# A change to a kernel

A Trainium2 kernel in raw Bass. Each change is traced through the code before it is run; then its result is given, and at the end why.

## The inputs

From the reference program:

~~~python
kernel_name = 'mk_conv_seq_d2_conv_nchw96_d1e003'
~~~

The reference program's inputs, by name, type and shape:

~~~text
x: float32 [16, 96, 64, 64]
L0_conv_fc1_w: float32 [96, 96]
L0_conv_fc1_b: float32 [96]
L0_conv_fc1_s: float32 [96]
L0_conv_fc1_t: float32 [96]
L0_conv_ew: float32 [192, 192]
L0_conv_eb: float32 [192]
L0_conv_es: float32 [192]
L0_conv_et: float32 [192]
L0_conv_fc2_w: float32 [96, 192]
L0_conv_fc2_b: float32 [96]
L0_conv_fc2_s: float32 [96]
L0_conv_fc2_t: float32 [96]
L1_conv_w1: float32 [576, 96]
L1_conv_g1: float32 [576]
L1_conv_b1: float32 [576]
L1_conv_m1: float32 [576]
L1_conv_v1: float32 [576]
L1_conv_wd: float32 [576, 1, 3, 3]
L1_conv_gd: float32 [576]
L1_conv_bd: float32 [576]
L1_conv_md: float32 [576]
L1_conv_vd: float32 [576]
L1_conv_w2: float32 [96, 576]
L1_conv_g2: float32 [96]
L1_conv_b2: float32 [96]
L1_conv_m2: float32 [96]
L1_conv_v2: float32 [96]
~~~

## The kernel

This version passes the check below. Parts that the changes do not touch are left out, as marked.

~~~python
import concourse.bass as bass
from concourse import mybir
from contextlib import ExitStack
B, C, H, W = 16, 96, 64, 64
WS = 8
NODES = WS * WS
O = 2 * C
KN = 8
HID = 576
FULL, HALF = HID // 128, HID % 128
PAIRS = (H // WS) * (W // WS) // 2
CHUNKS = H // WS
PPC = PAIRS // CHUNKS
CW = WS * W
STRIP = 16
STRIPS = H // STRIP
SLOTS = PAIRS // STRIPS
TAPS = 9
PADW = W + 2
ONE128 = 128
NPAIRS, NSTRIPS = B * PAIRS, B * STRIPS
def valid(v, n):
    return not isinstance(v, int) or 0 <= v < n
def misc_jobs(b, p):
    t, i = p // SLOTS, p % SLOTS
    jobs = []
    half = p // 16
    bi = b + half
    c0 = 4 if half == 0 else 0
    q = p % 16
    if valid(bi, B):
        if 1 <= q <= 4:
            jobs.append(("fc1", bi, c0 + q - 1))
        if 2 <= q <= 5:
            jobs.append(("ssq", bi, c0 + q - 2))
        if 9 <= q <= 12:
            jobs.append(("inv", bi, c0 + q - 9))
    if p % 4 == 1:
        bc, c = (b, (p - 5) // 4) if p >= 5 else (b - 1, CHUNKS - 1)
        if valid(bc, B):
            jobs.append(("fc2", bc, c))
    s = STRIPS * b + t - 2
    if valid(s, NSTRIPS) and i <= FULL:
        jobs += [("w1", s, i, m) for m in range(3 if i < FULL else 2)]
    if valid(s - 1, NSTRIPS) and i >= 4:
        jobs.append(("w2", s - 1, i - 4))
    return jobs
def part_of(jobs, part):
    return [k for k in range(len(jobs)) if k * 4 // len(jobs) == part]
def jobs_in(b, upto=PAIRS):
    return sum(len(misc_jobs(b, p)) for p in range(16 if b < 0 else 0, upto))
PER_IMAGE = jobs_in(1)
BEFORE = {-1: 0, 0: jobs_in(-1)}
# ... lines 54 to 57 left out
def jobs_before(b):
    return BEFORE[b] if isinstance(b, int) else BEFORE[1] + (b - 1) * PER_IMAGE
def job_at(b, p, kind, which):
    n = 0
    for pp in range(16 if isinstance(b, int) and b < 0 else 0, PAIRS):
        for j in misc_jobs(b, pp):
            n += 1
            if pp == p and j[0] == kind and j[-1] == which and (kind != "w1" or j[2] == p % SLOTS):
                return jobs_before(b) + n
    raise AssertionError((b, p, kind, which))
def bank_of(b, p, k):
    if not isinstance(b, int):
        b = 1
    return (jobs_before(b) + jobs_in(b, p) + k) % 2
def when(b, p, ago):
    p -= ago
    return (b, p) if p >= 0 else (b - 1, p + PAIRS)
def taps_of(i):
    first = [(g, k) for k in range(1, TAPS) for g in (0, 1)]
    second = [(g, k) for k in range(1, TAPS) for g in (2, 3, 4)]
    mine = {2: first[0:5], 3: first[5:10], 4: first[10:16],
            5: second[0:5], 6: second[5:10], 7: second[10:15]}.get(i, [])
    previous = {0: second[15:20], 1: second[20:24]}.get(i, [])
    return mine, previous
def tap_number(s, g, k):
    k -= 1
    return s * 5 * (TAPS - 1) + (2 * k + g if g < 2 else 2 * (TAPS - 1) + 3 * k + g - 2) + 1
def due(count):
    return not isinstance(count, int) or count > 0
def build(nc, x, p97, p128, rows97, consts, consts128, consts16, out):
    f32, f16, u32 = mybir.dt.float32, mybir.dt.float16, mybir.dt.uint32
    ALU, ACT, AX = mybir.AluOpType, mybir.ActivationFunctionType, mybir.AxisListType
    ctx = ExitStack()
    with ctx:
        def sb(name, shape, dt=f32):
            return ctx.enter_context(nc.sbuf_tensor(name, shape, dt))
        def pb(name, shape):
            return ctx.enter_context(nc.psum_tensor(name, shape, f32))
        def sem(name):
            return ctx.enter_context(nc.semaphore(name))
# ... lines 98 to 108 left out
        scd, shd = sb("scd", [128, 5]), sb("shd", [128, 5])
# ... lines 110 to 113 left out
        def col97(k):
            return w97[0:C, k:k + 1]
# ... lines 116 to 120 left out
        wd = w128[:, 8 * C:8 * C + 45].rearrange("p (g k) -> p g k", g=5)
# ... lines 122 to 131 left out
        LK = c16[0:32, 256:256 + KN * 128].rearrange("p (k m) -> p k m", k=KN)
# ... lines 133 to 137 left out
        ssq = sb("ssq", [128, 4 * PPC])
        clamped = sb("clamped", [128, 4 * PPC])
        inv = sb("inv", [128, 4 * PPC])
# ... lines 141 to 143 left out
        top8 = sb("top8", [128, 2, 8])
        idx = sb("idx", [128, 2, 8], u32)
        feat = sb("feat", [128, 2, 2, 2 * KN], f16)
        featT = sb("featT", [32, 2, NODES], f16)
        VU = sb("VU", [128, 2, 2, O])
        MV = sb("MV", [128, 2, 2, KN + 1, NODES])
# ... lines 150 to 155 left out
        hpad = sb("hpad", [128, 5, STRIP + 2, PADW])
        acc = sb("acc", [128, 2, 5, STRIP * W])
        res = sb("res", [C, 2, CW])
        pmisc = [pb(f"pmisc{k}", [128, 512]) for k in range(2)]
        pscore = pb("pscore", [128, 512])
# ... lines 161 to 169 left out
        store_done = [sem(f"store_done{k}") for k in range(2)]
        misc_ready, misc_evac = sem("misc_ready"), sem("misc_evac")
        ysq_ready, pool_step, inv_ready, diag_ready, xn_ready = (sem(n) for n in (
            "ysq_ready", "pool_step", "inv_ready", "diag_ready", "xn_ready"))
        score_ready, top8_ready, idx_ready, a_ready, feat_ready = (sem(n) for n in (
            "score_ready", "top8_ready", "idx_ready", "a_ready", "feat_ready"))
# ... lines 176 to 179 left out
        sp_passed, pool_passed, dve_passed = sem("sp_passed"), sem("pool_passed"), sem("dve_passed")
        hid_ready, tap0_done, tap_done, relu_done = (sem(n) for n in (
            "hid_ready", "tap0_done", "tap_done", "relu_done"))
        block = ctx.enter_context(nc.Block())
        def image_loop(eng, image, tail):
            image(-1, 16, PAIRS)
            image(0, 0, PAIRS)
            with eng.Fori(1, B - 1) as b:
                image(b, 0, PAIRS)
            image(B - 1, 0, PAIRS)
            image(B, 0, tail)
        @block.sync
        def _(sp):
            sp.dma_start(w97[:, :], p97).then_inc(param_load, 16)
            sp.dma_start(w128[:, :], p128).then_inc(param_load, 16)
            sp.dma_start(r97[:, :], rows97).then_inc(param_load, 16)
            sp.dma_start(cst[:, :], consts).then_inc(param_load, 16)
            sp.dma_start(eye128[:, :], consts128).then_inc(param_load, 16)
            sp.dma_start(c16f[:, :], consts16).then_inc(param_load, 16)
            xv = x.rearrange("b c row col -> b c (row col)")
            ov = out.rearrange("b c row col -> b c (row col)")
            def load_half(b, h):
                sp.dma_start(xin[:, h, :], xv[b, :, h * 4 * CW:(h + 1) * 4 * CW]).then_inc(xin_load[h], 16)
            def load_res(b, c):
                sp.dma_start(xres[:, c % 4, :], xv[b, :, c * CW:(c + 1) * CW]).then_inc(xres_load[c % 4], 16)
            load_half(0, 0)
            load_half(0, 1)
            def image(b, p0, p1):
                for p in range(p0, p1):
                    t, i = p // SLOTS, p % SLOTS
                    if p in (1, 6) and valid(b, B) and valid(b + 1, B):
                        h = p // 6
                        if due(count := CHUNKS * b + 4 * h + 4):
                            sp.wait_ge(ysq_ready, count)
                        sp.sem_inc(sp_passed, 1)
                        load_half(b + 1, h)
                    if isinstance(b, int) and b == -1 and p >= 28:
                        load_res(0, p - 28)
                    if p % 4 == 2:
                        bc, c = (b, (p - 6) // 4) if p >= 6 else (b - 1, CHUNKS - 1)
                        bl, cl = (bc, c + 4) if c < 4 else (bc + 1, c - 4)
                        if valid(bc, B) and valid(bl, B):
                            fb, fp = when(b, p, 1)
                            sp.wait_ge(misc_evac, job_at(fb, fp, "fc2", c))
                            sp.sem_inc(sp_passed, 1)
                            load_res(bl, cl)
                    for s, cc, at in ((STRIPS * b + t - 3, 0, 6), (STRIPS * b + t - 4, 1, 0)):
                        if i == at and valid(s, NSTRIPS):
                            fb, fp = when(b, p, 1)
                            sp.wait_ge(misc_evac, job_at(fb, fp, "w2", 2 * cc + 1))
                            sp.sem_inc(sp_passed, 1)
                            tt = (t - 3 if cc == 0 else t - 4) % STRIPS
                            bb = b - 1 if (t - 3 - cc) < 0 else b
                            c = 2 * tt + cc
                            sp.dma_start(ov[bb, :, c * CW:(c + 1) * CW], res[:, cc, :]).then_inc(store_done[cc], 16)
            image_loop(sp, image, TAIL)
            for k in range(2):
                sp.wait_ge(store_done[k], 16 * NSTRIPS)
        @block.gpsimd
        def _(pool):
            pool.wait_ge(consts_ready, 1)
            def inverse_norms(b, p, bi, h):
                n = 2 * bi + h
                fb, fp = when(b, p, 2)
                if due(count := job_at(fb, fp, "ssq", 4 * h + 3)):
                    pool.wait_ge(misc_evac, count)
                if due(count := 4 * n):
                    pool.wait_ge(diag_ready, count)
                pool.sem_inc(pool_passed, 1)
                nc.gpsimd.tensor_scalar(clamped[:, :], ssq[:, :], 1e-24, None, ALU.max).then_inc(pool_step, 1)
                pool.wait_ge(pool_step, 3 * n + 1)
                nc.gpsimd.tensor_tensor(inv[:, :], clamped[:, :], expo[:, 0:1].to_broadcast([128, 4 * PPC]),
                                        ALU.pow).then_inc(pool_step, 1)
                pool.wait_ge(pool_step, 3 * n + 2)
                nc.gpsimd.tensor_tensor(sqn[:, :], ssq[:, :], inv[:, :], ALU.mult).then_inc(pool_step, 1)
                pool.wait_ge(pool_step, 3 * n + 3)
                if due(count := 4 * n):
                    pool.wait_ge(xn_ready, count)
                pool.sem_inc(pool_passed, 1)
                nc.gpsimd.tensor_scalar(onesq[:, :, C], sqn[:, :], -0.5, None, ALU.mult).then_inc(inv_ready, 1)
            def image(b, p0, p1):
                for p in range(p0, p1):
                    if p % 16 == 7:
                        h = 1 if p == 7 else 0
                        bi = b if h else b + 1
                        if valid(bi, B):
                            inverse_norms(b, p, bi, h)
            image_loop(pool, image, TAIL)
        @block.tensor
        def _(pe):
            def shared_job(b, p, k, job):
                n = jobs_before(b) + jobs_in(b if isinstance(b, int) else 1, p) + k
                if due(count := n - 1):
                    pe.wait_ge(misc_evac, count)
                ps = pmisc[bank_of(b, p, k)]
                kind = job[0]
# ... lines 276 to 296 left out
                elif kind == "fc2":
# ... lines 298 to 307 left out
                    pe.wait_ge(xres_load[c % 4], 16 * (2 * bc + c // 4 + 1))
                    last = nc.tensor.matmul(ps[0:C, :].rearrange("p (win row col) -> p win row col", win=WS, row=WS),
                                            eye128[0:C, 0:C],
                                            xres[:, c % 4, :].rearrange("p (row win col) -> p win row col", row=WS,
                                                                        win=WS), start=False, stop=True)
                elif kind == "w1":
                    s, gr, m = job[1:]
                    t = (p // SLOTS - 2) % STRIPS
                    if gr == 0 and m == 0:
                        c = min(2 * t + 2, CHUNKS - 1)
                        fb, fp = when(b, p, 3 if c % 2 == 0 else 7)
                        pe.wait_ge(misc_evac, job_at(fb, fp, "fc2", c))
                    top = STRIP * t - 1
                    if gr < FULL:
                        r0, r1 = 6 * m, 6 * m + 6
                        lo, hi = max(top + r0, 0), min(top + r1, H)
# ... lines 324 to 326 left out
                    else:
                        for u in range(2):
                            first = top + 8 * u + 5 * m
                            lo, hi = max(first, 0), min(first + 5, H)
                            o = (lo - first) * W
                            last = nc.tensor.matmul(ps[64 * u:64 * u + 64, o:o + (hi - lo) * W],
                                                    w1T[:, FULL * 128:HID], x1[:, lo:hi, :], start=True, stop=True)
                else:
                    s, q = job[1:]
                    par = (p // SLOTS - 3) % 2
                    if q == 0:
                        if due(count := 5 * (s + 1)):
                            pe.wait_ge(relu_done, count)
                    for gr in range(FULL):
                        nc.tensor.matmul(ps[0:C, 0:4 * W], w2T[:, gr, :], acc[:, par, gr, q * 4 * W:(q + 1) * 4 * W],
                                         start=(gr == 0), stop=False)
                    u = 64 * (q // 2)
                    nc.tensor.matmul(ps[0:C, 0:4 * W], w2T[u:u + 64, FULL, :],
                                     acc[u:u + 64, par, FULL, (q % 2) * 4 * W:(q % 2 + 1) * 4 * W],
                                     start=False, stop=False)
                    row = STRIP * ((p // SLOTS - 3) % STRIPS) + 4 * q
                    last = nc.tensor.matmul(ps[0:C, 0:4 * W], eye128[0:C, 0:C], x1[:, row:row + 4, :],
                                            start=False, stop=True)
                last.then_inc(misc_ready, 1)
            def pair(p):
                p %= PAIRS
                return p // PPC, (p % PPC) * 128
            def scores(b, P, p):
# ... lines 355 to 360 left out
                S = pscore[:, 0:NODES]
# ... lines 362 to 368 left out
            def feature_transpose(P, p):
                if due(count := P + 1):
                    pe.wait_ge(feat_ready, count)
                if due(count := P - 2):
                    pe.wait_ge(self_gelu, count)
                if due(count := P):
                    pe.wait_ge(featT_evac, count)
                nc.tensor.matmul(pself[0:32, 256:320], feat[:, p % 2].rearrange("p f n -> p (f n)"), I2,
                                 start=True, stop=True).then_inc(featT_ready, 1)
            def expand(P, p):
                if due(count := P + 1):
                    pe.wait_ge(featT_evac, count)
                if due(count := P):
                    pe.wait_ge(onehot_ready, count)
                for k in range(KN):
                    last = nc.tensor.matmul(pone[:, k, :], LK[:, k, :], featT[:, p % 2, :], start=True, stop=True)
                last.then_inc(onehot_in, 1)
            def values(P, p):
                c, o = pair(p)
                if due(count := P):
                    pe.wait_ge(vu_evac, count)
                nc.tensor.matmul(pvu[:, 0:O], y[:, c, o:o + 128], wVU[:, 0, :], start=True, stop=True)
                for w in range(2):
                    last = nc.tensor.matmul(pvu[64 * (1 - w):64 * (1 - w) + 64, O:2 * O],
                                            y[:, c, o + 64 * w:o + 64 * w + 64], wVU[:, 1, :], start=True, stop=True)
                last.then_inc(vu_ready, 1)
            def gather(P, p, part):
                n = 3 * P + part
                if due(count := n - 1):
# ... lines 398 to 408 left out
            def gather_self(P, p):
                r = p % 2
                pe.wait_ge(featT_evac, P + 3 if not isinstance(P, int) else min(P + 3, NPAIRS))
                for w in range(2):
                    nc.tensor.matmul(pself[:, 64 * w:64 * w + 64], VU[:, r, w, 0:ONE128], MV[:, r, w, KN, :],
                                     start=True, stop=True)
                for w in range(2):
                    last = nc.tensor.matmul(pself[64 * w:64 * w + 64, 128:192], VU[:, r, w, ONE128:O],
                                            MV[:, r, w, KN, :], start=True, stop=True)
                last.then_inc(self_ready, 1)
            pe.wait_ge(consts_ready, 1)
            def image(b, p0, p1):
                for p in range(p0, p1):
                    P = PAIRS * b + p
                    jobs = misc_jobs(b, p)
                    if valid(P, NPAIRS):
                        if due(count := P + 1):
                            pe.wait_ge(onehot_ready, count)
                        if due(count := P + 1):
                            pe.wait_ge(vu_evac, count)
                        gather(P, p, 0)
                    if valid(P + 2, NPAIRS):
                        feature_transpose(P + 2, p + 2)
                    if valid(P + 3, NPAIRS):
                        scores(b, P + 3, p + 3)
                    if valid(P + 1, NPAIRS):
                        expand(P + 1, p + 1)
                    for k in part_of(jobs, 0):
                        shared_job(b, p, k, jobs[k])
                    if valid(P, NPAIRS):
                        gather(P, p, 1)
                    for k in part_of(jobs, 1):
                        shared_job(b, p, k, jobs[k])
                    if valid(P + 1, NPAIRS):
                        values(P + 1, p + 1)
                    if valid(P, NPAIRS):
                        gather(P, p, 2)
                    for k in part_of(jobs, 2):
                        shared_job(b, p, k, jobs[k])
                    if valid(P, NPAIRS):
                        gather_self(P, p)
                    for k in part_of(jobs, 3):
                        shared_job(b, p, k, jobs[k])
            image_loop(pe, image, TAIL)
        @block.scalar
        def _(act):
            def shared_evac(b, p, k, job):
                n = jobs_before(b) + jobs_in(b if isinstance(b, int) else 1, p) + k
                ps = pmisc[bank_of(b, p, k)]
                kind = job[0]
                act.wait_ge(misc_ready, n + 1)
                if kind == "fc1":
                    bi, c = job[1:]
                    if due(count := PAIRS * (bi - 1) + PPC * (c + 1)):
                        act.wait_ge(vu_ready, count)
                    if due(count := CHUNKS * (bi - 1) + c + 1):
                        act.wait_ge(xn_ready, count)
                    src = ps[0:C, :].rearrange("p (row win col) -> p row win col", row=WS, win=WS)
                    dst = y[0:C, c, :].rearrange("p (win row col) -> p row win col", win=WS, row=WS)
                    nc.scalar.activation(dst, src, ACT.Identity, bias=l0sc[:, 0:1],
                                         scale=col97(V97 + 1)).then_inc(misc_evac, 1)
                    act.wait_ge(misc_evac, n + 1)
                    nc.scalar.activation(ysq[:, c % 2, :], y[0:C, c, :], ACT.Square).then_inc(ysq_ready, 1)
                elif kind == "ssq":
                    bi, c = job[1:]
                    if c % 4 == 0:
                        if due(count := 2 * bi + c // 4):
                            act.wait_ge(inv_ready, count)
                    nc.scalar.activation(ssq[:, (c % 4) * PPC:(c % 4 + 1) * PPC], ps[:, 0:PPC],
                                         ACT.Copy).then_inc(misc_evac, 1)
                elif kind == "inv":
                    bi, c = job[1:]
                    if due(count := CHUNKS * bi + c - 1):
                        act.wait_ge(xn_ready, count)
                    nc.scalar.activation(invb[:, c % 2, :], ps[0:C + 1, :], ACT.Copy).then_inc(misc_evac, 1)
                elif kind == "fc2":
                    bc, c = job[1:]
                    src = ps[0:C, :].rearrange("p (win row col) -> p win row col", win=WS, row=WS)
                    dst = x1[:, c * WS:(c + 1) * WS, :].rearrange("p row (win col) -> p win row col", win=WS)
                    nc.scalar.activation(dst, src, ACT.Identity, bias=l0sc[:, 1:2]).then_inc(misc_evac, 1)
                elif kind == "w1":
                    s, gr, m = job[1:]
                    t = (p // SLOTS - 2) % STRIPS
                    if m == 0:
                        if due(count := tap_number(s - 1, gr, TAPS - 1)):
                            act.wait_ge(tap_done, count)
                    sc, sh = sc1[:, gr:gr + 1], sh1[:, gr:gr + 1]
                    if gr < FULL:
# ... lines 497 to 504 left out
                        nc.scalar.activation(hpad[:, gr, r0:r1, 1:W + 1],
                                             ps[:, o:o + (r1 - r0) * W].rearrange("p (row col) -> p row col", col=W),
                                             ACT.Relu, bias=sh, scale=sc).then_inc(misc_evac, 1)
                    else:
                        edge = 0 if (t == 0 and m == 0) else 1 if (t == STRIPS - 1 and m == 1) else None
                        if edge is None:
                            nc.scalar.activation(hpad[:, gr, 5 * m:5 * m + 5, 1:W + 1],
                                                 ps[:, 0:5 * W].rearrange("p (row col) -> p row col", col=W),
                                                 ACT.Relu, bias=sh, scale=sc).then_inc(misc_evac, 1)
                        else:
                            zr = 9 * edge
                            h = 64 * edge
                            nc.scalar.activation(hpad[h:h + 64, gr, zr, 1:W + 1], zrow[h:h + 64, :], ACT.Copy)
                            for u in range(2):
# ... lines 519 to 523 left out
                                last = nc.scalar.activation(
                                    hpad[h:h + 64, gr, r0:r1, 1:W + 1],
                                    ps[h:h + 64, o:o + (r1 - r0) * W].rearrange("p (row col) -> p row col", col=W),
                                    ACT.Relu, bias=sh[h:h + 64, :], scale=sc[h:h + 64, :])
                            last.then_inc(misc_evac, 1)
                    if m == (2 if gr < FULL else 1):
                        act.wait_ge(misc_evac, n + 1)
                        rows = STRIP if gr < FULL else STRIP // 2
                        nc.scalar.activation(
                            acc[:, t % 2, gr, 0:rows * W].rearrange("p (row col) -> p row col", col=W),
                            hpad[:, gr, 0:rows, 0:W], ACT.Copy, scale=wd[:, gr, 0:1]).then_inc(tap0_done, 1)
                else:
                    s, q = job[1:]
                    cc = q // 2
                    if q % 2 == 0:
                        if due(count := 16 * s):
                            act.wait_ge(store_done[cc], count)
                    nc.scalar.activation(res[:, cc, (q % 2) * 4 * W:(q % 2 + 1) * 4 * W], ps[0:C, 0:4 * W],
                                         ACT.Identity, bias=sc2[:, 1:2]).then_inc(misc_evac, 1)
            def featT_copy(P, p):
                act.wait_ge(featT_ready, P + 1)
                if due(count := P - 1):
                    act.wait_ge(onehot_in, count)
                nc.scalar.activation(featT[:, p % 2, :], pself[0:32, 256:320], ACT.Copy).then_inc(featT_evac, 1)
            def onehot(P, p):
                act.wait_ge(onehot_in, P + 1)
                if due(count := P - 1):
                    act.wait_ge(self_ready, count)
                for w in range(2):
                    h = 64 * w
                    last = nc.scalar.activation(MV[h:h + 64, p % 2, w, 0:KN, :], pone[h:h + 64, :, :], ACT.Relu,
                                                bias=nbias[h:h + 64, :], scale=1.0)
                last.then_inc(onehot_ready, 1)
            def vu_copy(P, p):
                act.wait_ge(vu_ready, P + 1)
                r = p % 2
                nc.scalar.activation(VU[0:64, r, 0, :], pvu[0:64, 0:O], ACT.Copy)
                nc.scalar.activation(VU[64:128, r, 0, :], pvu[64:128, O:2 * O], ACT.Copy)
                nc.scalar.activation(VU[0:64, r, 1, :], pvu[0:64, O:2 * O], ACT.Copy)
                nc.scalar.activation(VU[64:128, r, 1, :], pvu[64:128, 0:O], ACT.Copy).then_inc(vu_evac, 1)
            def gelu(P, p, part):
                act.wait_ge(gather_ready, 3 * P + part + 1)
                if part == 0:
                    if due(count := P - 1):
                        act.wait_ge(hid_ready, count)
                nc.scalar.activation(g[:, p % 2, part, 0:KN, :],
                                     pg[(3 * p + part) % 2][:, :].rearrange("p (k n) -> p k n", k=KN),
                                     ACT.Gelu).then_inc(gelu_done, 1)
            def gelu_self(P, p):
                act.wait_ge(self_ready, P + 1)
                nc.scalar.activation(g[:, p % 2, :, KN, :],
                                     pself[:, 0:192].rearrange("p (c n) -> p c n", c=3),
                                     ACT.Gelu).then_inc(self_gelu, 1)
            def relu2(b, p, s, par, groups):
                for gr in groups:
                    if due(count := tap_number(s, gr, TAPS - 1)):
                        act.wait_ge(tap_done, count)
                    n = STRIP * W if gr < FULL else STRIP * W // 2
                    nc.scalar.activation(acc[:, par, gr, 0:n], acc[:, par, gr, 0:n], ACT.Relu,
                                         bias=shd[:, gr:gr + 1], scale=scd[:, gr:gr + 1]).then_inc(relu_done, 1)
            def diagonals(bi, c):
                act.wait_ge(inv_ready, 2 * bi + c // 4 + 1)
                for j in range(PPC):
                    k = (c % 4) * PPC + j
                    last = nc.scalar.activation(diag[:, c % 2, j, :], eye128[:, :], ACT.Copy, scale=inv[:, k:k + 1])
                last.then_inc(diag_ready, 1)
            act.wait_ge(bn_sqrt_in, 4)
            nc.scalar.activation(v2_row, v2_row, ACT.Sqrt).then_inc(bn_sqrt_out, 1)
            nc.scalar.activation(bn[:, 0:2, :], bn[:, 0:2, :], ACT.Sqrt).then_inc(bn_sqrt_out, 1)
            nc.scalar.activation(tmp2[:, 0:1], tmp2[:, 0:1], ACT.Sqrt).then_inc(bn_sqrt_out, 1)
            act.wait_ge(consts_ready, 1)
            def image(b, p0, p1):
                for p in range(p0, p1):
                    t, i = p // SLOTS, p % SLOTS
                    P = PAIRS * b + p
                    jobs = misc_jobs(b, p)
                    h = 1 if p < 16 else 0
                    bi = b if h else b + 1
                    if valid(P, NPAIRS):
                        gelu(P, p, 0)
                    if valid(P + 2, NPAIRS):
                        featT_copy(P + 2, p + 2)
                    if valid(P + 1, NPAIRS):
                        onehot(P + 1, p + 1)
                    for k in part_of(jobs, 0):
                        shared_evac(b, p, k, jobs[k])
                    if valid(P, NPAIRS):
                        gelu(P, p, 1)
                    for k in part_of(jobs, 1):
                        shared_evac(b, p, k, jobs[k])
                    if 8 <= p % 16 <= 11 and valid(bi, B):
                        diagonals(bi, 4 * h + p % 16 - 8)
                    if valid(P + 1, NPAIRS):
                        vu_copy(P + 1, p + 1)
                    if valid(P, NPAIRS):
                        gelu(P, p, 2)
                    for k in part_of(jobs, 2):
                        shared_evac(b, p, k, jobs[k])
                    if valid(P, NPAIRS):
                        gelu_self(P, p)
                    for k in part_of(jobs, 3):
                        shared_evac(b, p, k, jobs[k])
                    s = STRIPS * b + t - 2
                    if i == 5 and valid(s, NSTRIPS):
                        relu2(b, p, s, t % 2, (0, 1))
                    if i == 2 and valid(s - 1, NSTRIPS):
                        relu2(b, p, s - 1, (t - 1) % 2, (2, 3, 4))
            image_loop(act, image, TAIL)
        @block.vector
        def _(dve):
            steps = [0]
            def step(ins):
                steps[0] += 1
                ins.then_inc(dve_setup, 1)
                dve.wait_ge(dve_setup, steps[0])
# ... lines 639 to 661 left out
            EPS = 1e-5
# ... lines 663 to 675 left out
            step(nc.vector.tensor_tensor(fc2T, fc2T, fc2s_row.unsqueeze(1).to_broadcast([128, 3, C]), ALU.mult))
            step(nc.vector.tensor_tensor(w2T, w2T, g2_row.unsqueeze(1).to_broadcast([128, 5, C]), ALU.mult))
            step(nc.vector.tensor_tensor(sc2[:, 0:1], col97(V97 + 6), tmp2[:, 0:1], ALU.mult))
            step(nc.vector.tensor_tensor(sc2[:, 1:2], col97(V97 + 8), sc2[:, 0:1], ALU.mult))
            nc.vector.tensor_tensor(sc2[:, 1:2], col97(V97 + 7), sc2[:, 1:2], ALU.subtract).then_inc(consts_ready, 1)
            def neighbours(P, p):
                r = p % 2
                if due(count := P + 1):
                    dve.wait_ge(score_ready, count)
                dve.sem_inc(dve_passed, 1)
                nc.vector.max(top8[:, r, :], pscore[:, 0:NODES]).then_inc(top8_ready, 1)
                if due(count := P + 1):
                    dve.wait_ge(top8_ready, count)
                dve.sem_inc(dve_passed, 1)
                nc.vector.max_index(idx[:, r, :], top8[:, r, :], pscore[:, 0:NODES]).then_inc(idx_ready, 1)
            def features(P, p):
                r = p % 2
                if due(count := P + 1):
                    dve.wait_ge(idx_ready, count)
                if due(count := P - 1):
                    dve.wait_ge(featT_ready, count)
                fa = feat[:, r, 0, :].rearrange("p (win k) -> p win k", win=2)
                fb = feat[:, r, 1, :].rearrange("p (win k) -> p win k", win=2)
                nc.vector.scalar_tensor_tensor(out=fa, in0=idx[:, r, :].unsqueeze(1).to_broadcast([128, 2, KN]),
                                               scalar=-32.0, in1=maskw, op0=ALU.add, op1=ALU.mult).then_inc(a_ready, 1)
                if due(count := P + 1):
                    dve.wait_ge(a_ready, count)
                nc.vector.scalar_tensor_tensor(out=fb, in0=fa, scalar=-1.0, in1=fa, op0=ALU.mult,
                                               op1=ALU.mult).then_inc(feat_ready, 1)
            def normalise(b, p, bi, c):
                fb, fp = when(b, p, 1)
                if due(count := job_at(fb, fp, "inv", c)):
                    dve.wait_ge(misc_evac, count)
                if due(count := PAIRS * (bi - 1) + PPC * (c + 1)):
                    dve.wait_ge(score_ready, count)
                nc.vector.tensor_tensor(xn[:, c, :], y[:, c, :], invb[:, c % 2, :], ALU.mult).then_inc(xn_ready, 1)
            def maxima(P, p):
                c, j, r = (p % PAIRS) // PPC, p % PPC, p % 2
                if due(count := P + 1):
                    dve.wait_ge(self_gelu, count)
                nc.vector.tensor_reduce(hid[:, c % 2, j, :, :], g[:, r].rearrange("p c k n -> p c n k"),
                                        op=ALU.max, axis=AX.X).then_inc(hid_ready, 1)
            def tap(s, sp_, gr, k):
                dy, dx = k // 3, k % 3
                n = STRIP if gr < FULL else STRIP // 2
                src = hpad[:, gr, dy:dy + n, dx:dx + W]
                dst = acc[:, sp_, gr, 0:n * W].rearrange("p (row col) -> p row col", col=W)
                wk = wd[:, gr, k:k + 1]
                if k == 1:
                    dve.wait_ge(tap0_done, 5 * s + gr + 1)
                else:
                    dve.wait_ge(tap_done, tap_number(s, gr, k - 1))
                nc.vector.scalar_tensor_tensor(out=dst, in0=src, scalar=wk, in1=dst, op0=ALU.mult,
                                               op1=ALU.add).then_inc(tap_done, 1)
            def image(b, p0, p1):
                for p in range(p0, p1):
                    t, i = p // SLOTS, p % SLOTS
                    P = PAIRS * b + p
                    s = STRIPS * b + t - 2
                    mine, previous = taps_of(i)
                    taps = [(s, t % 2, gr, k) for gr, k in mine if valid(s, NSTRIPS)]
                    taps += [(s - 1, (t - 1) % 2, gr, k) for gr, k in previous if valid(s - 1, NSTRIPS)]
                    new = valid(P + 3, NPAIRS)
                    ahead = 0 if i == 2 else 2
                    for a in taps[:ahead]:
                        tap(*a)
                    h = 1 if p < 16 else 0
                    bi = b if h else b + 1
                    if 10 <= p % 16 <= 13 and valid(bi, B):
                        normalise(b, p, bi, 4 * h + p % 16 - 10)
                    if new:
                        neighbours(P + 3, p + 3)
                    for a in taps[ahead:3]:
                        tap(*a)
                    if new:
                        features(P + 3, p + 3)
                    for a in taps[3:]:
                        tap(*a)
                    if valid(P - 1, NPAIRS):
                        maxima(P - 1, p - 1)
            image_loop(dve, image, TAIL)
TAIL = 3 * SLOTS + 1
P97 = C + HID + 12
P128 = 11 * C + 45 + 40
CF = 81 + NODES
C16 = 256 + KN * 128
def kernel(**inputs):
    import numpy as np
# ... lines 764 to 766 left out
    def l0(n):
        return f["L0_conv_" + n]
    def l1(n):
        return f["L1_conv_" + n]
    def grouped(v):
        v = v.reshape(HID, -1)
        full = v[:FULL * 128].reshape(FULL, 128, -1).transpose(1, 0, 2)
        half = np.concatenate([v[FULL * 128:]] * 2, 0)[:, None, :]
        return np.concatenate([full, half], 1)
# ... lines 776 to 817 left out
    args = [nc.dram_tensor(f"in_{n}_dram", a.shape, mybir.dt.from_np(a.dtype), kind="ExternalInput").ap()
            for n, a in arrays.items()]
    out = nc.dram_tensor("out_0_dram", f["x"].shape, mybir.dt.float32, kind="ExternalOutput").ap()
# ... lines 821 to 824 left out
~~~

## The check

Each version is built for the chip and then run in the instruction-level simulator with its race detector on. The run must end, and the outputs must be finite and agree with the reference within bounds. A version can fail by a data race, a semaphore race, a deadlock, NaN or inf, wrong values, a read of memory that it has not written, or a refusal by the build. The simulator fills memory that was never written with NaN and refuses most reads of bytes that still belong to an earlier tile.

## Change 1, to the kernel above

~~~diff
--- before.py
+++ after.py
@@ -21,29 +21,50 @@
 NPAIRS, NSTRIPS = B * PAIRS, B * STRIPS
 def valid(v, n):
     return not isinstance(v, int) or 0 <= v < n
+FC1_AT = {2: 0, 3: 1, 4: 2, 6: 3}
+SSQ_AT = {3: 0, 4: 1, 5: 2, 7: 3}
+NORMS_AT = 8
+DIAG_AT = {9: 0, 10: 1, 11: 2, 13: 3}
+INV_AT = {10: 0, 11: 1, 12: 2, 14: 3}
+XN_AT = {11: 0, 12: 1, 13: 2, 15: 3}
+W1_AT = {-2: [(0, 0), (0, 1)], -1: [(0, 2)], 0: [(1, 0), (1, 1)], 1: [(1, 2)],
+         2: [(2, 0), (2, 1), (2, 2), (3, 0)], 3: [(3, 1), (3, 2), (4, 0)], 4: [(4, 1)]}
+TAP0_AT = {0: 0, 1: 1, 3: 2, 4: 3, 5: 4}
+RELU2_AT = {7: 0, 8: 1, 11: 2, 12: 3, 13: 4}
+W2_AT = {14: 0, 15: 1, 16: 2, 20: 3}
+FIRST = [(g, k) for k in range(1, TAPS) for g in (0, 1)]
+SECOND = [(g, k) for k in range(1, TAPS) for g in (2, 3, 4)]
+TAP_AT = {2: FIRST[0:5], 3: FIRST[5:9], 4: FIRST[9:13], 5: FIRST[13:] + SECOND[:2],
+          6: SECOND[2:7], 7: SECOND[7:12], 8: SECOND[12:18], 9: SECOND[18:]}
+def due_in(table, b, p):
+    found = []
+    for o in sorted(table, reverse=True):
+        if (p - o) % SLOTS == 0:
+            k = (p - o) // SLOTS - 2
+            if valid(STRIPS * b + k, NSTRIPS):
+                found.append((k % STRIPS, STRIPS * b + k, table[o]))
+    return found
 def misc_jobs(b, p):
-    t, i = p // SLOTS, p % SLOTS
     jobs = []
     half = p // 16
     bi = b + half
     c0 = 4 if half == 0 else 0
     q = p % 16
     if valid(bi, B):
-        if 1 <= q <= 4:
-            jobs.append(("fc1", bi, c0 + q - 1))
-        if 2 <= q <= 5:
-            jobs.append(("ssq", bi, c0 + q - 2))
-        if 9 <= q <= 12:
-            jobs.append(("inv", bi, c0 + q - 9))
+        if q in FC1_AT:
+            jobs.append(("fc1", bi, c0 + FC1_AT[q]))
+        if q in SSQ_AT:
+            jobs.append(("ssq", bi, c0 + SSQ_AT[q]))
+        if q in INV_AT:
+            jobs.append(("inv", bi, c0 + INV_AT[q]))
     if p % 4 == 1:
         bc, c = (b, (p - 5) // 4) if p >= 5 else (b - 1, CHUNKS - 1)
         if valid(bc, B):
             jobs.append(("fc2", bc, c))
-    s = STRIPS * b + t - 2
-    if valid(s, NSTRIPS) and i <= FULL:
-        jobs += [("w1", s, i, m) for m in range(3 if i < FULL else 2)]
-    if valid(s - 1, NSTRIPS) and i >= 4:
-        jobs.append(("w2", s - 1, i - 4))
+    for t, s, fours in due_in(W2_AT, b, p):
+        jobs.append(("w2", t, s, fours))
+    for t, s, parts in due_in(W1_AT, b, p):
+        jobs += [("w1", t, s, part) for part in parts]
     return jobs
 def part_of(jobs, part):
     return [k for k in range(len(jobs)) if k * 4 // len(jobs) == part]
@@ -62,7 +83,7 @@
     for pp in range(16 if isinstance(b, int) and b < 0 else 0, PAIRS):
         for j in misc_jobs(b, pp):
             n += 1
-            if pp == p and j[0] == kind and j[-1] == which and (kind != "w1" or j[2] == p % SLOTS):
+            if pp == p and j[0] == kind and j[-1] == which:
                 return jobs_before(b) + n
     raise AssertionError((b, p, kind, which))
 def bank_of(b, p, k):
@@ -72,13 +93,6 @@
 def when(b, p, ago):
     p -= ago
     return (b, p) if p >= 0 else (b - 1, p + PAIRS)
-def taps_of(i):
-    first = [(g, k) for k in range(1, TAPS) for g in (0, 1)]
-    second = [(g, k) for k in range(1, TAPS) for g in (2, 3, 4)]
-    mine = {2: first[0:5], 3: first[5:10], 4: first[10:16],
-            5: second[0:5], 6: second[5:10], 7: second[10:15]}.get(i, [])
-    previous = {0: second[15:20], 1: second[20:24]}.get(i, [])
-    return mine, previous
 def tap_number(s, g, k):
     k -= 1
     return s * 5 * (TAPS - 1) + (2 * k + g if g < 2 else 2 * (TAPS - 1) + 3 * k + g - 2) + 1
@@ -207,8 +221,8 @@
             def image(b, p0, p1):
                 for p in range(p0, p1):
                     t, i = p // SLOTS, p % SLOTS
-                    if p in (1, 6) and valid(b, B) and valid(b + 1, B):
-                        h = p // 6
+                    if p in (1, 8) and valid(b, B) and valid(b + 1, B):
+                        h = p // 8
                         if due(count := CHUNKS * b + 4 * h + 4):
                             sp.wait_ge(ysq_ready, count)
                         sp.sem_inc(sp_passed, 1)
@@ -223,15 +237,15 @@
                             sp.wait_ge(misc_evac, job_at(fb, fp, "fc2", c))
                             sp.sem_inc(sp_passed, 1)
                             load_res(bl, cl)
-                    for s, cc, at in ((STRIPS * b + t - 3, 0, 6), (STRIPS * b + t - 4, 1, 0)):
-                        if i == at and valid(s, NSTRIPS):
+                    for t, s, q in due_in({o + 1: q for o, q in W2_AT.items()}, b, p):
+                        if q % 2 == 1:
                             fb, fp = when(b, p, 1)
-                            sp.wait_ge(misc_evac, job_at(fb, fp, "w2", 2 * cc + 1))
+                            sp.wait_ge(misc_evac, job_at(fb, fp, "w2", q))
                             sp.sem_inc(sp_passed, 1)
-                            tt = (t - 3 if cc == 0 else t - 4) % STRIPS
-                            bb = b - 1 if (t - 3 - cc) < 0 else b
-                            c = 2 * tt + cc
-                            sp.dma_start(ov[bb, :, c * CW:(c + 1) * CW], res[:, cc, :]).then_inc(store_done[cc], 16)
+                            c = 2 * t + q // 2
+                            bb = b if t == (p - 1) // SLOTS - 3 - q // 3 else b - 1
+                            sp.dma_start(ov[bb, :, c * CW:(c + 1) * CW], res[:, q // 2, :]).then_inc(
+                                store_done[q // 2], 16)
             image_loop(sp, image, TAIL)
             for k in range(2):
                 sp.wait_ge(store_done[k], 16 * NSTRIPS)
@@ -240,7 +254,7 @@
             pool.wait_ge(consts_ready, 1)
             def inverse_norms(b, p, bi, h):
                 n = 2 * bi + h
-                fb, fp = when(b, p, 2)
+                fb, fp = when(b, p, 1)
                 if due(count := job_at(fb, fp, "ssq", 4 * h + 3)):
                     pool.wait_ge(misc_evac, count)
                 if due(count := 4 * n):
@@ -259,8 +273,8 @@
                 nc.gpsimd.tensor_scalar(onesq[:, :, C], sqn[:, :], -0.5, None, ALU.mult).then_inc(inv_ready, 1)
             def image(b, p0, p1):
                 for p in range(p0, p1):
-                    if p % 16 == 7:
-                        h = 1 if p == 7 else 0
+                    if p % 16 == NORMS_AT:
+                        h = 1 if p < 16 else 0
                         bi = b if h else b + 1
                         if valid(bi, B):
                             inverse_norms(b, p, bi, h)
@@ -311,11 +325,10 @@
                                             xres[:, c % 4, :].rearrange("p (row win col) -> p win row col", row=WS,
                                                                         win=WS), start=False, stop=True)
                 elif kind == "w1":
-                    s, gr, m = job[1:]
-                    t = (p // SLOTS - 2) % STRIPS
+                    t, s, (gr, m) = job[1:]
                     if gr == 0 and m == 0:
                         c = min(2 * t + 2, CHUNKS - 1)
-                        fb, fp = when(b, p, 3 if c % 2 == 0 else 7)
+                        fb, fp = when(b, p, 1 if c % 2 == 0 else 5)
                         pe.wait_ge(misc_evac, job_at(fb, fp, "fc2", c))
                     top = STRIP * t - 1
                     if gr < FULL:
@@ -332,8 +345,8 @@
                             last = nc.tensor.matmul(ps[64 * u:64 * u + 64, o:o + (hi - lo) * W],
                                                     w1T[:, FULL * 128:HID], x1[:, lo:hi, :], start=True, stop=True)
                 else:
-                    s, q = job[1:]
-                    par = (p // SLOTS - 3) % 2
+                    t, s, q = job[1:]
+                    par = t % 2
                     if q == 0:
                         if due(count := 5 * (s + 1)):
                             pe.wait_ge(relu_done, count)
@@ -344,7 +357,7 @@
                     nc.tensor.matmul(ps[0:C, 0:4 * W], w2T[u:u + 64, FULL, :],
                                      acc[u:u + 64, par, FULL, (q % 2) * 4 * W:(q % 2 + 1) * 4 * W],
                                      start=False, stop=False)
-                    row = STRIP * ((p // SLOTS - 3) % STRIPS) + 4 * q
+                    row = STRIP * t + 4 * q
                     last = nc.tensor.matmul(ps[0:C, 0:4 * W], eye128[0:C, 0:C], x1[:, row:row + 4, :],
                                             start=False, stop=True)
                 last.then_inc(misc_ready, 1)
@@ -487,8 +500,7 @@
                     dst = x1[:, c * WS:(c + 1) * WS, :].rearrange("p row (win col) -> p win row col", win=WS)
                     nc.scalar.activation(dst, src, ACT.Identity, bias=l0sc[:, 1:2]).then_inc(misc_evac, 1)
                 elif kind == "w1":
-                    s, gr, m = job[1:]
-                    t = (p // SLOTS - 2) % STRIPS
+                    t, s, (gr, m) = job[1:]
                     if m == 0:
                         if due(count := tap_number(s - 1, gr, TAPS - 1)):
                             act.wait_ge(tap_done, count)
@@ -526,14 +538,8 @@
                                     ps[h:h + 64, o:o + (r1 - r0) * W].rearrange("p (row col) -> p row col", col=W),
                                     ACT.Relu, bias=sh[h:h + 64, :], scale=sc[h:h + 64, :])
                             last.then_inc(misc_evac, 1)
-                    if m == (2 if gr < FULL else 1):
-                        act.wait_ge(misc_evac, n + 1)
-                        rows = STRIP if gr < FULL else STRIP // 2
-                        nc.scalar.activation(
-                            acc[:, t % 2, gr, 0:rows * W].rearrange("p (row col) -> p row col", col=W),
-                            hpad[:, gr, 0:rows, 0:W], ACT.Copy, scale=wd[:, gr, 0:1]).then_inc(tap0_done, 1)
                 else:
-                    s, q = job[1:]
+                    t, s, q = job[1:]
                     cc = q // 2
                     if q % 2 == 0:
                         if due(count := 16 * s):
@@ -574,13 +580,18 @@
                 nc.scalar.activation(g[:, p % 2, :, KN, :],
                                      pself[:, 0:192].rearrange("p (c n) -> p c n", c=3),
                                      ACT.Gelu).then_inc(self_gelu, 1)
-            def relu2(b, p, s, par, groups):
-                for gr in groups:
-                    if due(count := tap_number(s, gr, TAPS - 1)):
-                        act.wait_ge(tap_done, count)
-                    n = STRIP * W if gr < FULL else STRIP * W // 2
-                    nc.scalar.activation(acc[:, par, gr, 0:n], acc[:, par, gr, 0:n], ACT.Relu,
-                                         bias=shd[:, gr:gr + 1], scale=scd[:, gr:gr + 1]).then_inc(relu_done, 1)
+            def tap0(b, p, t, gr, ago):
+                fb, fp = when(b, p, ago)
+                act.wait_ge(misc_evac, job_at(fb, fp, "w1", (gr, 2 if gr < FULL else 1)))
+                rows = STRIP if gr < FULL else STRIP // 2
+                nc.scalar.activation(acc[:, t % 2, gr, 0:rows * W].rearrange("p (row col) -> p row col", col=W),
+                                     hpad[:, gr, 0:rows, 0:W], ACT.Copy, scale=wd[:, gr, 0:1]).then_inc(tap0_done, 1)
+            def relu2(s, par, gr):
+                if due(count := tap_number(s, gr, TAPS - 1)):
+                    act.wait_ge(tap_done, count)
+                n = STRIP * W if gr < FULL else STRIP * W // 2
+                nc.scalar.activation(acc[:, par, gr, 0:n], acc[:, par, gr, 0:n], ACT.Relu,
+                                     bias=shd[:, gr:gr + 1], scale=scd[:, gr:gr + 1]).then_inc(relu_done, 1)
             def diagonals(bi, c):
                 act.wait_ge(inv_ready, 2 * bi + c // 4 + 1)
                 for j in range(PPC):
@@ -603,6 +614,8 @@
                         gelu(P, p, 0)
                     if valid(P + 2, NPAIRS):
                         featT_copy(P + 2, p + 2)
+                    for t, s, gr in due_in({o: gr for o, gr in TAP0_AT.items() if o != 1}, b, p):
+                        tap0(b, p, t, gr, 1)
                     if valid(P + 1, NPAIRS):
                         onehot(P + 1, p + 1)
                     for k in part_of(jobs, 0):
@@ -611,8 +624,8 @@
                         gelu(P, p, 1)
                     for k in part_of(jobs, 1):
                         shared_evac(b, p, k, jobs[k])
-                    if 8 <= p % 16 <= 11 and valid(bi, B):
-                        diagonals(bi, 4 * h + p % 16 - 8)
+                    if p % 16 in DIAG_AT and valid(bi, B):
+                        diagonals(bi, 4 * h + DIAG_AT[p % 16])
                     if valid(P + 1, NPAIRS):
                         vu_copy(P + 1, p + 1)
                     if valid(P, NPAIRS):
@@ -623,11 +636,10 @@
                         gelu_self(P, p)
                     for k in part_of(jobs, 3):
                         shared_evac(b, p, k, jobs[k])
-                    s = STRIPS * b + t - 2
-                    if i == 5 and valid(s, NSTRIPS):
-                        relu2(b, p, s, t % 2, (0, 1))
-                    if i == 2 and valid(s - 1, NSTRIPS):
-                        relu2(b, p, s - 1, (t - 1) % 2, (2, 3, 4))
+                    for t, s, gr in due_in({1: TAP0_AT[1]}, b, p):
+                        tap0(b, p, t, gr, 0)
+                    for t, s, gr in due_in(RELU2_AT, b, p):
+                        relu2(s, t % 2, gr)
             image_loop(act, image, TAIL)
         @block.vector
         def _(dve):
@@ -678,26 +690,28 @@
             step(nc.vector.tensor_tensor(sc2[:, 0:1], col97(V97 + 6), tmp2[:, 0:1], ALU.mult))
             step(nc.vector.tensor_tensor(sc2[:, 1:2], col97(V97 + 8), sc2[:, 0:1], ALU.mult))
             nc.vector.tensor_tensor(sc2[:, 1:2], col97(V97 + 7), sc2[:, 1:2], ALU.subtract).then_inc(consts_ready, 1)
-            def neighbours(P, p):
-                r = p % 2
+            def largest(P, p):
                 if due(count := P + 1):
                     dve.wait_ge(score_ready, count)
                 dve.sem_inc(dve_passed, 1)
-                nc.vector.max(top8[:, r, :], pscore[:, 0:NODES]).then_inc(top8_ready, 1)
+                nc.vector.max(top8[:, p % 2, :], pscore[:, 0:NODES]).then_inc(top8_ready, 1)
+            def indices(P, p):
+                r = p % 2
                 if due(count := P + 1):
                     dve.wait_ge(top8_ready, count)
                 dve.sem_inc(dve_passed, 1)
                 nc.vector.max_index(idx[:, r, :], top8[:, r, :], pscore[:, 0:NODES]).then_inc(idx_ready, 1)
-            def features(P, p):
+            def feature_a(P, p):
                 r = p % 2
                 if due(count := P + 1):
                     dve.wait_ge(idx_ready, count)
                 if due(count := P - 1):
                     dve.wait_ge(featT_ready, count)
-                fa = feat[:, r, 0, :].rearrange("p (win k) -> p win k", win=2)
-                fb = feat[:, r, 1, :].rearrange("p (win k) -> p win k", win=2)
-                nc.vector.scalar_tensor_tensor(out=fa, in0=idx[:, r, :].unsqueeze(1).to_broadcast([128, 2, KN]),
+                nc.vector.scalar_tensor_tensor(out=feat[:, r, 0, :].rearrange("p (win k) -> p win k", win=2),
+                                               in0=idx[:, r, :].unsqueeze(1).to_broadcast([128, 2, KN]),
                                                scalar=-32.0, in1=maskw, op0=ALU.add, op1=ALU.mult).then_inc(a_ready, 1)
+            def feature_b(P, p):
+                fa, fb = feat[:, p % 2, 0, :], feat[:, p % 2, 1, :]
                 if due(count := P + 1):
                     dve.wait_ge(a_ready, count)
                 nc.vector.scalar_tensor_tensor(out=fb, in0=fa, scalar=-1.0, in1=fa, op0=ALU.mult,
@@ -729,32 +743,33 @@
                                                op1=ALU.add).then_inc(tap_done, 1)
             def image(b, p0, p1):
                 for p in range(p0, p1):
-                    t, i = p // SLOTS, p % SLOTS
                     P = PAIRS * b + p
-                    s = STRIPS * b + t - 2
-                    mine, previous = taps_of(i)
-                    taps = [(s, t % 2, gr, k) for gr, k in mine if valid(s, NSTRIPS)]
-                    taps += [(s - 1, (t - 1) % 2, gr, k) for gr, k in previous if valid(s - 1, NSTRIPS)]
+                    taps = [(s, t % 2, gr, k) for t, s, entries in due_in(TAP_AT, b, p) for gr, k in entries]
                     new = valid(P + 3, NPAIRS)
-                    ahead = 0 if i == 2 else 2
-                    for a in taps[:ahead]:
-                        tap(*a)
                     h = 1 if p < 16 else 0
                     bi = b if h else b + 1
-                    if 10 <= p % 16 <= 13 and valid(bi, B):
-                        normalise(b, p, bi, 4 * h + p % 16 - 10)
-                    if new:
-                        neighbours(P + 3, p + 3)
-                    for a in taps[ahead:3]:
+                    for a in taps[0:2]:
                         tap(*a)
                     if new:
-                        features(P + 3, p + 3)
-                    for a in taps[3:]:
+                        largest(P + 3, p + 3)
+                    if p % 16 in XN_AT and valid(bi, B):
+                        normalise(b, p, bi, 4 * h + XN_AT[p % 16])
+                    for a in taps[2:3]:
                         tap(*a)
+                    if new:
+                        indices(P + 3, p + 3)
+                    for a in taps[3:4]:
+                        tap(*a)
+                    if new:
+                        feature_a(P + 3, p + 3)
                     if valid(P - 1, NPAIRS):
                         maxima(P - 1, p - 1)
+                    if new:
+                        feature_b(P + 3, p + 3)
+                    for a in taps[4:]:
+                        tap(*a)
             image_loop(dve, image, TAIL)
-TAIL = 3 * SLOTS + 1
+TAIL = 3 * SLOTS + 6
 P97 = C + HID + 12
 P128 = 11 * C + 45 + 40
 CF = 81 + NODES
~~~

### Trace

1. Hunks in order.
   - Tables and `due_in` replace the slot arithmetic in `misc_jobs`, which sets the order of all `pmisc` jobs.
   - `job_at` drops its w1 clause. `taps_of` is removed.
   - sync: the load of xin half 1 moves from p=6 to p=8, and stores of `res` are keyed by `W2_AT`+1.
   - gpsimd: norms move from slot 7 to slot 8, with ago 1.
   - tensor: w1 waits on fc2 with ago 1 or 5; w2 takes `par = t % 2`.
   - scalar: `tap0` leaves the w1 evacuation and becomes its own call writing `acc`. `relu2` handles one group per call, and `diagonals` uses `DIAG_AT`.
   - vector: `neighbours` and `features` are each split in two, and taps come from `TAP_AT`.
   - `TAIL` goes from 25 to 30.

2. Constants: PAIRS 32, SLOTS 8, STRIPS 4, FULL 4, PPC 4. `due_in` gives strip k at p = 8(k+2)+o. Call 8(k+2) the base. Strips 0, 1, 2, 3 have bases 16, 24, 32, 40, and a p of 32 or more is p-32 of the next image.

3. Are the job count and bank parity sound? Per image: fc1 8, ssq 8, inv 8, fc2 8, w1 14×4=56, w2 16, total 104. That is even, so `bank_of` with b=1 holds for every looped image. For b=1 the smallest k is -4 (p=4, o=20), so s=0 is valid and the loop body is uniform. At b=1, p=0, `when` names image 0 slot 31, counted back from BEFORE[1]. Slot 31 has the same jobs in images 0 and 1, so the number agrees. The left-out definition of BEFORE[1] is not judged.

4. Does w1 read x1 too early? Strip 0 starts at p=14 and waits for chunk 2, whose fc2 is at 13 (ago 1). Strips 1 and 2 start at 22 and 30, with fc2 at 21 and 29. Strip 3 is at 38 (p=6), and chunk 7 is at 33 (p=1), ago 5. These match. x1 reuse: w2 of strip 0 reads chunk 0 at 30, 31 and chunk 1 at 32, 36, while the next image writes them at 37 and 41. Strip 3 reads at 54 to 60 and chunk 6 is rewritten at 61. The scalar `misc_ready` wait orders each pair.

5. Norm chain. ssq c=3 is at slot 7 and pool at 8 asks ago 1. diag is at 9, 10, 11, 13, inv at 10, 11, 12, 14, xn at 11, 12, 13, 15, each one slot on. diag c=2 at 11 overwrites the c=0 buffer after the scalar queue has waited for inv c=0 at slot 10. Scores for chunk 4 run at p=13 with xn at 11, and for chunk 0 at p=29 with xn at 27. This chain closes, apart from waits in left-out lines. The xin half 1 reload at p=8 waits for `ysq_ready` 8b+8, reached from the fc1 at slot 6.

6. Taps and tap0 counts. `TAP_AT` covers FIRST 0:5, 5:9, 9:13, 13:16 and SECOND 0:2, 2:7, 7:12, 12:18, 18:24, so `tap_number` is met in order. tap0 gr 0 to 4 at offsets 0, 1, 3, 4, 5 asks for jobs at -1, 1, 2, 3, 4. The table holds (0,2), (1,2), (2,2), (3,2), (4,1) there. hpad reuse is held by `if m == 0:` with `tap_done`. No fault.

7. Is `acc` free when tap0 writes it? `acc` is [128, 2, 5, 1024], indexed `t % 2`, so strip s shares its half with s-2. w2 of s-2 runs at its offsets 14, 15, 16, 20, which in the frame of s are -2, -1, 0 and 4. tap0 of s gr 0 runs at offset 0, gr 1 at 1, gr 2 at 3. The old schedule put w2 at 12 to 15, all before 16. The new one overlaps.

8. First instance: image 1, p=0 (absolute 32). `misc_jobs` gives [w2 strip 0 q=2, w1 (1,0), w1 (1,1)] and w2 falls in part 0. The tensor queue reads `acc[:, par, gr, q * 4 * W:(q + 1) * 4 * W]` with par 0, gr 0, columns 512:768. The scalar queue in the same p runs `tap0` for strip 2, gr 0, writing `acc[:, t % 2, gr, 0:rows * W]`: half 0, columns 0:1024.

9. Does some wait order them? In that p the scalar queue has waited for `gather_ready` of part 0 and for `featT_ready`, both incremented before the tensor queue's shared jobs. tap0's own wait is `misc_evac` for w1 (0,2) at p=31, an earlier job. The `misc_ready` wait covering w2 q=2 comes in `shared_evac`, after tap0. On the reading side, `pe.wait_ge(misc_evac, count)` with n-1 requires only jobs before this one, and the `relu_done` wait fires only at q=0. Neither side waits for the other. The engines are independent, as the Trainium skill's architecture overview states, and nothing but a semaphore orders them. The question stays open as a fault: matmul read against activation write of the same bytes.

10. q=3 is worse. It runs at absolute 36, after tap0 of strip 2 at 32. It reads gr 0 columns 768:1024, already overwritten and receiving vector taps at 34, 35, 36 (FIRST 0:5, 5:9, 9:13). The tensor queue has no wait on `tap_done`, so taps of slot 36 are also unordered with this read. Even if the race resolved kindly, chunk 1's second half would be computed from strip 2's partial sums.

11. Remaining places. Stores: q=1 at base+16 gives (p-1)//8-3=k, and q=3 at base+21 gives (p-1)//8-4=k, so the image choice is right. The last store is at 29, inside TAIL 30. `res` reuse waits for `store_done`. `relu2` at 7, 8, 11, 12, 13 follows the last taps at 5 and 9 and precedes w2 at 14. On the vector queue, `feature_b` after `maxima` waits for self_gelu from the preceding slot, so no cycle appears. Its 2-D views have equal shapes.

12. Forecast: the run builds and proceeds through image 0 until the strip 2 tap0 meets the strip 0 w2 q=2 read on the same half of `acc`, with no semaphore between them. The race is present in the synchronisation on any schedule. The wrong values at q=3 come later, so a data race is met first.

Verdict before the run: it fails with a data race (chance of passing: 3 in 100).

### Result

The version failed with a data race.

~~~text
RaceCondition: Single-core race (core 0)
WRITE(acc) without proper synchronization with prior op READ(acc) which is PE instruction #1063, but this WRITE is only synchronized with PE instructions through #1048.
Prior Instruction I-2096 :  PE Matmult wait:S[misc_evac]>=R[PE_tmp_2093] out=[dt.float32@pmisc0_set:[[512, 96], [1, 256]]] in=[dt.float32@acc_set+512:[[10240, 128], [1, 256]], dt.float32@w128_set+288:[[1141, 128], [1, 96]]] start_tensor_calc=True stop_tensor_calc=False tile_size=(128, 128) tile_position=(0, 0) 
Current Instruction I-7012 : ACT Activation wait:S[misc_evac]>=R[Activation_tmp_7009] out=[dt.float32@acc_set:[[10240, 128], [1, 1024]]] in=[dt.float32@hpad_set:[[5940, 128], [66, 16], [1, 64]], 0, dt.float32@w128_set+768:[[1141, 128], [1, 1]], 0] func=ActivationFunctionType.Copy  update:S[tap0_done]++1
~~~

## Trying a fix

Steps 7 to 10 found it: PE #1063 is the w2 q=2 read at acc_set+512; ACT's tap0 write of 1024 columns is ordered only through #1048. All four w2 jobs must precede w1 (0, 2), whose evacuation tap0 awaits, so relu2 moves earlier and the store's image formula follows.

~~~diff
--- before.py
+++ after.py
@@ -31,6 +31,6 @@
          2: [(2, 0), (2, 1), (2, 2), (3, 0)], 3: [(3, 1), (3, 2), (4, 0)], 4: [(4, 1)]}
 TAP0_AT = {0: 0, 1: 1, 3: 2, 4: 3, 5: 4}
-RELU2_AT = {7: 0, 8: 1, 11: 2, 12: 3, 13: 4}
-W2_AT = {14: 0, 15: 1, 16: 2, 20: 3}
+RELU2_AT = {7: 0, 8: 1, 9: 2, 10: 3, 11: 4}
+W2_AT = {12: 0, 13: 1, 14: 2, 15: 3}
 FIRST = [(g, k) for k in range(1, TAPS) for g in (0, 1)]
 SECOND = [(g, k) for k in range(1, TAPS) for g in (2, 3, 4)]
@@ -244,5 +244,5 @@
                             sp.sem_inc(sp_passed, 1)
                             c = 2 * t + q // 2
-                            bb = b if t == (p - 1) // SLOTS - 3 - q // 3 else b - 1
+                            bb = b if t == (p - 1) // SLOTS - 3 else b - 1
                             sp.dma_start(ov[bb, :, c * CW:(c + 1) * CW], res[:, q // 2, :]).then_inc(
                                 store_done[q // 2], 16)
~~~

The last w2 read falls at offset 15, ahead of w1 (0, 2) in the same job list, so tap0's queue has passed its misc_ready. The final relu2 at 11 precedes w2 at 12. Stores fall at 14 and 16, both giving (p - 1) // 8 - 3. The relu2 at 9 waits for taps of its own slot, but the vector queue needs nothing later from ACT. The total stays 104. Hidden faults in left-out lines are the main risk. Chance of passing: 84 in 100.

The patched version passed the check.

The pass bears out the cause: the old order of the `acc` reads and `tap0` is back, through a `misc_ready` wait already passed. The patched version was not run on a chip. It cures the fault by putting all four w2 jobs back at their old offsets, 12 to 15, so it gives up the later places for w2; the rest of the new schedule stays, except that the stores and `relu2` of groups 2 to 4 run earlier. "All four w2 jobs must precede w1 (0, 2)" is too strong: for the bytes of `acc`, a `tap0` placed after the last w2 evacuation would also do, provided that the vector taps, which wait for `tap0_done`, still come after it. The `relu2` and store hunks were not tested alone.

## Why change 1 failed

Engines synchronise only through semaphores, as the Trainium skill's architecture overview has it, so a wait that comes later in the writer's queue, or that names an earlier job, does not cover the read. Before the change w2 ran at offsets 12 to 15, and the scalar queue had evacuated all four jobs before it overwrote that half. A chip has the same unordered read and write, so it can be harmed (not run).

The trace in hindsight. The forecast of a data race was right. Steps 7 to 9 decided it: the shared half, the overlapping columns, and a `tap0` issued ahead of the wait that would have covered the matmul.

Step 10's second overlap, q=3 at offset 20, was not reached by the failing run. The patched version does not have it, because q=3 sits at 15. Step 3 left BEFORE[1] open and step 5 left some waits open, since those lines are left out. The patched version keeps the fc1, ssq, norms and inv tables of the change, and its pass speaks for them in the simulator only.

To carry over. When a schedule table moves a reader of a double-buffered tile later, express its slots in the frame of the strip that reuses that half. Then check that the overwriting engine has already passed a wait covering the last read, including the order of calls inside a shared slot.
